# A change to a kernel

A Trainium2 kernel in raw Bass. Each change is traced through the code before it is run; then its result is given, and at the end why.

## The inputs

The reference program's inputs, by name, type and shape:

~~~text
x: float32 [2, 1024, 256]
fside_Bx1x1024x16_0: float32 [2, 1, 256, 16]
cond_1024: float32 [2, 256]
L0_cond_W: float32 [256, 256]
L0_cond_fc_bias: float32 [256]
L0_ffn_router_weight: float32 [256, 16]
L0_ffn_gate_up_proj: float32 [16, 256, 256]
L0_ffn_gate_up_proj_bias: float32 [16, 256]
L0_ffn_down_proj: float32 [16, 128, 256]
L0_ffn_down_proj_bias: float32 [16, 256]
~~~

## The kernel

This version passes the check below. Parts that the changes do not touch are left out, as marked.

~~~python
import math
import concourse.bass as bass
from concourse import mybir
from contextlib import ExitStack
FP32 = mybir.dt.float32
FP32R = mybir.dt.float32r
BF16 = mybir.dt.bfloat16
U32 = mybir.dt.uint32
I32 = mybir.dt.int32
ALU = mybir.AluOpType
ACT = mybir.ActivationFunctionType
AX = mybir.AxisListType
ALPHA, LIMIT = 1.702, 7.0
GLU_MAX = LIMIT / (1.0 + math.exp(-ALPHA * LIMIT))
def adaln_moe_ffn(nc, x, fside, cond, cond_w, fc_bias, router_w, gate_up, gate_up_bias, down, down_bias, out):
    P = 128
    B, S, H = x.shape
    R = fside.shape[3]
    E, _, F2 = gate_up.shape
# ... lines 20 to 22 left out
    NT = T // P
    HC = H // P
    GT = 4
    NG = NT // GT
    GPB = NG // B
# ... lines 28 to 37 stand in the diff
    REGION = T + P
    DUMMY = E * REGION
    XROWS = DUMMY + P
    WCOLS = 1024
# ... lines 42 to 48 stand in the diff
    SKIP = T * TOPK
    x_v = x.rearrange("b (t p) h -> p (b t) h", p=P)
    out_v = out.rearrange("b (t p) h -> p (b t) h", p=P)
    xs = nc.dram_tensor("dispatched", (XROWS, RW), FP32, kind="Internal").ap()
# ... lines 53 to 55 left out
    with ctx:
        def sb(name, shape, dt=FP32):
            return ctx.enter_context(nc.sbuf_tensor(name, shape, dt))
        def sem(name):
            return ctx.enter_context(nc.semaphore(name))
# ... lines 61 to 67 left out
        wgu = {"hi": sb("wgu_hi", [P, E * HC * F2], FP32R), "lo": wgu_raw[:, :].bitcast(FP32R)}
        wd = {"hi": sb("wd_hi", [P, E * H], FP32R), "lo": wd_raw[:, :].bitcast(FP32R)}
# ... lines 70 to 72 left out
        bias_of = sb("bias_of", [P, NB], FP32R)
        pick = sb("pick", [V, P])
# ... lines 75 to 78 left out
        ones_f = sb("ones_f", [V, 1])
        before = sb("before", [V, V])
        before_e = sb("before_e", [V, V])
        iota_e = sb("iota_e", [P, E])
        ebase = sb("ebase", [P, E])
        iota_blk = sb("iota_blk", [V, NB])
        iota_row = sb("iota_row", [V, NB])
        iota_cnt = sb("iota_cnt", [V, 2, NT])
# ... lines 87 to 95 stand in the diff
        fsT = room[0:R, 1, :].rearrange("r (b h) -> r b h", b=B)
        fsTs = room[0:R, 2, :].rearrange("r (b h) -> r b h", b=B)
# ... lines 98 to 102 left out
        top = sb("top", [P, NT, 8])
# ... lines 104 to 106 left out
        gsum = sb("gsum", [P, NG, CLASSES, E], BF16)
# ... lines 108 to 110 left out
        ldif = sb("ldif", [P, NT])
        score = sb("score", [P, TOPK, NT])
# ... lines 113 to 134 stand in the diff
        blk_e = sb("blk_e", [P, NB])
        yg = sb("yg", [P, YG, RW])
        second = sb("second", [P, 4])
        idx = sb("idx", [P, NB], U32)
# ... lines 139 to 150 left out
        bank = [ctx.enter_context(nc.psum_tensor(f"bank{i}", [P, 512], FP32)) for i in range(8)]
        s_ident0 = sem("s_ident0")
        s_ident = sem("s_ident")
        s_const = sem("s_const")
# ... lines 155 to 160 left out
        s_x = [sem(f"s_x{g}") for g in range(NG)]
        s_w = [sem(f"s_w{n}") for n in range(CHUNKS)]
# ... lines 163 to 186 left out
        s_lg = sem("s_lg")
# ... lines 188 to 191 left out
        s_slot = sem("s_slot")
        s_v = sem("s_v")
# ... lines 194 to 200 stand in the diff
        s_size = sem("s_size")
        s_pre = sem("s_pre")
        s_own = sem("s_own")
        s_tab_ps = sem("s_tab_ps")
        s_table = sem("s_table")
        s_blk_e = sem("s_blk_e")
        s_landed = sem("s_landed")
        s_yg = [sem(f"s_yg{n}") for n in range(YG // 2)]
        s_ygT_ps = sem("s_ygT_ps")
# ... lines 210 to 220 left out
        s_stored = [sem(f"s_stored{u}") for u in range(STORES)]
        s_up1 = sem("s_up1")
        s_back = [[sem(f"s_back{g}{h}") for h in range(2)] for g in range(NG)]
        s_score = sem("s_score")
        s_ldif = sem("s_ldif")
        s_sum = sem("s_sum")
        s_out = sem("s_out")
        xT_ps = [bank[c] for c in range(HC)]
        cond_ps = [bank[2 + c] for c in range(HC)]
        lg_ps = bank[4][:, 0:GT * E].rearrange("p (t e) -> p t e", t=GT)
# ... lines 231 to 246 stand in the diff
        dn_ps = [bank[6 + i][:, :].rearrange("p (j h) -> p j h", j=2) for i in range(2)]
        block = ctx.enter_context(nc.Block())
        def need(eng, semaphore, value):
            if value > 0:
                eng.wait_ge(semaphore, value)
        def table_values(engine, row, start, n, top_value):
            return nc.values_load_multi_w_load_instructions(
                row[0:1, start:start + n], engines=[engine], min_val=0, max_val=top_value,
                skip_runtime_bounds_check_because="the table's rows and experts come from counts that sum to "
                                                  "the number of pairs, whatever the inputs")[1]
        halves = [[range(t, t + GT // 2) for t in (g * GT, g * GT + GT // 2)] for g in range(NG)]
        def in_pair(p):
            return min(2, NB - 2 * p)
        SUM_AT = {PAIRS - 5 + n: (n // 2, n % 2) for n in range(NG)}
        STORE_AT = {p + 1: 2 * n for n, p in enumerate(SUM_AT)}
# ... lines 262 to 266 left out
        def _(sp):
# ... lines 268 to 300 left out
            sp.dma_start(xs[DUMMY:XROWS, :].rearrange("(a b) c -> a b c", b=PAD_ROWS), pad[:, :, :]).then_inc(s_dummy, 16)
# ... lines 302 to 311 left out
            sp.wait_ge(s_table, 1)
# ... lines 313 to 316 left out
            def load_blocks(lo, hi):
                rows = table_values(mybir.EngineType.SP, table[0:1, 0, :], lo, hi - lo, XROWS - P)
                for r in range(lo, hi):
                    if r >= YG and r % 4 == 0:
                        sp.wait_ge(s_idx, (r - YG) // 4 + 1)
                    sp.dma_start(yg[:, r % YG, :], xs[bass.ds(rows[r - lo], P), :]).then_inc(s_yg[r % YG // 2], 16)
            rows_landed = sp.value_load(wait_early[0:1, 1:2], min_val=1, max_val=2)
            for g in range(NG - 1):
                sp.wait_ge(s_disp[g], 16 * TOPK * GT)
            sp.wait_ge(s_rows, rows_landed)
            load_blocks(EARLY, SOON)
            sp.wait_ge(s_rows, 2)
# ... lines 329 to 339 left out
            sp.wait_ge(s_landed, 1)
# ... lines 341 to 348 left out
            for u in range(STORES):
                sp.wait_ge(s_stored[u], 16 * sum(in_pair(p) for p in range(u, PAIRS, STORES)))
        @block.gpsimd
        def _(pool):
            nc.gpsimd.memset(ident[:, :], 0.0).then_inc(s_ident0, 1)
            pool.wait_ge(s_ident0, 1)
            nc.gpsimd.affine_select(out=ident[:, :], in_=ident[:, :], compare_op=ALU.not_equal, fill=1.0,
                                    base=0, pattern=[[-1, P]], channel_multiplier=1).then_inc(s_ident, 1)
            nc.gpsimd.memset(pad[:, :, 0:H], 0.0).then_inc(s_pad, 1)
            nc.gpsimd.memset(pad[:, :, H:H + 1], float(SKIP)).then_inc(s_pad, 1)
# ... lines 359 to 363 left out
            iota(iota_e[:, :], pattern=[[1, E]], base=0, channel_multiplier=0).then_inc(s_const, 1)
            iota(ebase[:, :], pattern=[[REGION, E]], base=0, channel_multiplier=0).then_inc(s_const, 1)
            iota(yrow[:, :, H], pattern=[[TOPK * P, NT]], base=0, channel_multiplier=TOPK).then_inc(s_dest, 1)
            pool.wait_ge(s_const, 1)
            nc.gpsimd.affine_select(out=tri[:, :], in_=tri[:, :], compare_op=ALU.is_gt, fill=0.0,
                                    base=0, pattern=[[1, P]], channel_multiplier=-1).then_inc(s_const, 1)
            nc.gpsimd.memset(ones_f[:, :], 1.0).then_inc(s_const, 1)
            nc.gpsimd.memset(before[:, :], 1.0).then_inc(s_const, 1)
            nc.gpsimd.memset(before_e[:, :], 1.0).then_inc(s_const, 1)
            nc.gpsimd.memset(pick[:, :], 0.0).then_inc(s_const, 1)
            nc.gpsimd.memset(gub[:, :].bitcast(FP32), 0.0).then_inc(s_gub0, 1)
            nc.gpsimd.memset(dnb[:, :].bitcast(FP32), 0.0).then_inc(s_dnb0, 1)
# ... lines 376 to 387 stand in the diff
                                    base=0, pattern=[[0, CLASSES], [1, E]], channel_multiplier=-1).then_inc(s_const, 1)
            nc.gpsimd.affine_select(out=late[:, :], in_=late[:, :], compare_op=ALU.is_ge, fill=0.0,
# ... lines 390 to 418 stand in the diff
                for part in range(4):
                    cols = slice(part * WCOLS // 4, (part + 1) * WCOLS // 4)
                    nc.gpsimd.tensor_tensor(chunk((wgu["lo"], wd["lo"]), n)[:, cols],
                                            chunk((wgu_raw, wd_raw), n)[:, cols],
                                            chunk((wgu["hi"], wd["hi"]), n)[:, cols].bitcast(FP32),
                                            ALU.subtract).then_inc(s_wlo_pool, 1)
            pool.wait_ge(s_dest, 1)
            for g in range(NG):
                pool.wait_ge(s_slot, g + 1)
                for h in range(2):
                    pool.wait_ge(s_yn, 2 * g + h + 1)
                    for t in halves[g][h]:
                        for k in range(TOPK):
                            nc.gpsimd.indirect_dma_start(
                                out=xs, out_offset=bass.IndirectOffsetOnAxis(ap=slot[:, t, k:k + 1], axis=0),
# ... lines 434 to 437 left out
            pool.sem_inc(s_rows, 1)
            last_row = pool.to_reg(SKIP - 1)
            for p in range(PAIRS):
                pool.wait_ge(s_idx, p // 2 + 1)
                pool.wait_ge(s_res, p + 1)
                for n in range(2 * p, 2 * p + in_pair(p)):
                    nc.gpsimd.indirect_dma_start(
                        out=rs, out_offset=bass.IndirectOffsetOnAxis(ap=idx[:, n:n + 1], axis=0),
                        in_=res[:, n % RES, :], in_offset=None,
                        bounds_check=last_row, oob_is_err=False).then_inc(s_stored[p % STORES], 16)
        @block.scalar
        def _(act_e):
            act_e.preload_act_table(ACT.Gelu)
            act_e.wait_ge(s_fsT_ps, 1)
            nc.scalar.activation(fsT[:, :, :], bank[4][0:R, :].rearrange("r (b h) -> r b h", b=B),
                                 ACT.Copy).then_inc(s_fsT, 1)
            act_e.wait_ge(s_wT_ps, 1)
            nc.scalar.activation(wT[:, :, :], bank[5][:, :].rearrange("p (c h) -> p c h", c=HC),
                                 ACT.Copy).then_inc(s_wT, 1)
            act_e.wait_ge(s_xT_ps, HC)
            nc.scalar.activation(xT[:, 0, 1, :], xT_ps[1][:, :], ACT.Copy).then_inc(s_xT_act, 1)
            def weights_hi(n):
                act_e.wait_ge(s_w[n], 16)
                nc.scalar.activation(chunk((wgu["hi"], wd["hi"]), n), chunk((wgu_raw, wd_raw), n),
                                     ACT.Copy).then_inc(s_whi, 1)
            def gelu(g, oc):
                act_e.wait_ge(s_cond, g * HC + oc + 1)
                if g >= 2 and oc == 0:
                    act_e.wait_ge(s_yn_ps, 2 * (g - 1))
                nc.scalar.activation(yT[:, g % 2, oc, :], cond_ps[oc][:, :], ACT.Gelu,
                                     bias=cbias[:, g // GPB, oc:oc + 1]).then_inc(s_yT, 1)
            def rows_by_token(g):
                for h in range(2):
                    act_e.wait_ge(s_yn_ps, 2 * g + h + 1)
                    t = g * GT + 2 * h
                    nc.scalar.activation(yrow[:, t:t + 2, 0:H], yn_ps[h], ACT.Copy).then_inc(s_yn, 1)
            def copy_xT(g):
                for c in range(HC):
                    act_e.wait_ge(s_xT_ps, g * HC + c + 1)
# ... lines 477 to 505 stand in the diff
            def load_early(*blocks):
                for r in blocks:
                    act_e.dma_start(yg[:, r, :], xs[bass.ds(rows[r], P), :]).then_inc(s_yg[r // 2], 16)
            def y_hi(p):
                b, n = p % 2, in_pair(p)
                act_e.wait_ge(s_ygT_ps, p + 1)
                need(act_e, s_gu, p - 1)
                nc.scalar.activation(ygT["hi"][:, b, 0:n], ygT_ps[b][:, 0:n], ACT.Copy).then_inc(s_yhi, 1)
            def act_hi(p):
                b, n = p % 2, in_pair(p)
                act_e.wait_ge(s_actT_ps, p + 1)
                need(act_e, s_dn, p - 1)
                nc.scalar.activation(actT["hi"][:, b, 0:n, :], actT_ps[:, 0:n, :], ACT.Copy).then_inc(s_ahi, 1)
            def gelu_sigmoid(p):
                b, n = p % 2, in_pair(p)
                act_e.wait_ge(s_gu, p + 1)
# ... lines 522 to 524 left out
            def copy_res(p):
                b, n = p % 2, in_pair(p)
                act_e.wait_ge(s_dn, p + 1)
# ... lines 528 to 530 left out
            def store_sums(t):
                act_e.wait_ge(s_sum, t + 2)
                act_e.dma_start(out_v[:, t:t + 2, :], x_sb[:, t:t + 2, :]).then_inc(s_out, 16)
# ... lines 534 to 554 left out
            act_e.wait_ge(s_out, 16 * NT // 2)
        @block.tensor
        def _(pe):
# ... lines 558 to 606 left out
            def logits(g):
                pe.wait_ge(s_yT, (g + 1) * HC)
                if g >= 1:
                    pe.wait_ge(s_lg, g)
# ... lines 611 to 625 left out
            def expert_counts(column, groups):
                for n, g in enumerate(groups):
                    nc.tensor.matmul(cnt_ps[:, column:column + 1],
                                     gsum[:, g, :, :].rearrange("p c e -> p (c e)"), ones_b[:, 0:1],
                                     start=(n == 0), stop=(n == len(groups) - 1))
            def ranks(g):
# ... lines 632 to 640 stand in the diff
                nc.tensor.matmul(rank_ps, tri[:, :], multi[:, :, :], start=True, stop=False)
                for q in range(GT - 1):
                    n = GT - 1 - q
                    last = nc.tensor.matmul(rank_ps[:, q + 1:GT, :], ones_b[:, :],
                                            multi[:, q:q + 1, :].broadcast_to([P, n, E]),
                                            start=False, stop=(g == 0 and q == GT - 2))
                for j in range(g):
                    last = nc.tensor.matmul(rank_ps, ones_b[:, :], gsum[:, j, 0:1, :].broadcast_to([P, GT, E]),
                                            start=False, stop=(j == g - 1))
# ... lines 650 to 658 stand in the diff
            side_product(1)
            pe.wait_ge(s_weff, 1)
            cond_product(0, 0)
            cond_product(0, 1)
# ... lines 663 to 697 stand in the diff
                    for c in range(HC):
                        last = nc.tensor.transpose(ygT_ps[p % 2][:, j, c, :], yg[:, (2 * p + j) % YG, c * P:(c + 1) * P],
                                                   ident[:, :])
                last.then_inc(s_ygT_ps, 1)
            def gate_up_product(p):
                pe.wait_ge(s_ylo, p + 1)
                for j in range(in_pair(p)):
                    e = owners[2 * p + j]
                    nc.tensor.matmul(gu_ps[p % 2][:, j, :],
                                     bias_of[:, 2 * p + j:2 * p + j + 1].broadcast_to([P, P]), gub[:, :],
                                     start=True, stop=False)
                    for c in range(HC):
                        for n, (yp, wp) in enumerate(TERMS):
# ... lines 711 to 714 left out
            def transpose_act(p):
                pe.wait_ge(s_act, p + 1)
                need(pe, s_alo, p)
                for j in range(in_pair(p)):
                    last = nc.tensor.transpose(actT_ps[:, j, :], act[:, p % 2, j, :], ident[:, :])
                last.then_inc(s_actT_ps, 1)
            def down_product(p):
                pe.wait_ge(s_alo, p + 1)
                need(pe, s_res, p - 1)
                for j in range(in_pair(p)):
                    e = owners[2 * p + j]
                    nc.tensor.matmul(dn_ps[p % 2][:, j, :],
                                     bias_of[:, 2 * p + j:2 * p + j + 1].broadcast_to([P, P]), dnb[:, :],
                                     start=True, stop=False)
                    for n, (ap, wp) in enumerate(TERMS):
                        last = nc.tensor.matmul(dn_ps[p % 2][:, j, :], actT[ap][:, p % 2, j, :],
# ... lines 731 to 750 stand in the diff
                if p >= 1:
                    transpose_act(p - 1)
                if p == 2:
                    pe.wait_ge(s_wlo, CHUNKS - POOL_CHUNKS)
# ... lines 755 to 757 left out
            down_product(PAIRS - 2)
            transpose_act(PAIRS - 1)
            down_product(PAIRS - 1)
        @block.vector
        def _(dve):
            own_steps = [0]
            def after(ins):
                own_steps[0] += 1
                ins.then_inc(s_v, 1)
                dve.wait_ge(s_v, own_steps[0])
            dve.wait_ge(s_fsT, 1)
            nc.vector.tensor_scalar(fsTs[:, :, :], fsT[:, :, :], 1.0 / (H * R), None, ALU.mult).then_inc(s_fsT, 1)
            def add_side(b):
                dve.wait_ge(s_side_ps, b + 1)
                dve.wait_ge(s_wT, 1)
                nc.vector.tensor_tensor(weff[:, b, :, :], bank[6 + b][:, :].rearrange("p (c h) -> p c h", c=HC),
                                        wT[:, :, :], ALU.add).then_inc(s_weff, 1)
            def split_biases():
                dve.wait_ge(s_eb, 32)
                ups = braw[:, 0, 1:F2:2]
                nc.vector.tensor_scalar(ups, ups, 1.0, None, ALU.add).then_inc(s_ups, 1)
                dve.wait_ge(s_ups, 1)
                nc.vector.tensor_copy(bsplit["hi"][:, :, :], braw[:, :, :]).then_inc(s_bsplit, 1)
                dve.wait_ge(s_bsplit, 1)
                nc.vector.tensor_tensor(bsplit["lo"][:, :, :], braw[:, :, :], bsplit["hi"][:, :, :].bitcast(FP32),
                                        ALU.subtract).then_inc(s_bsplit, 1)
            def weights_lo(*chunks):
                for n in chunks:
                    dve.wait_ge(s_whi, n + 1)
                    nc.vector.tensor_tensor(chunk((wgu["lo"], wd["lo"]), n), chunk((wgu_raw, wd_raw), n),
                                            chunk((wgu["hi"], wd["hi"]), n).bitcast(FP32),
                                            ALU.subtract).then_inc(s_wlo, 1)
            def copy_xT(g):
                for c in range(HC if g else 1):
                    dve.wait_ge(s_xT_ps, g * HC + c + 1)
                    nc.vector.tensor_copy(xT[:, g % 2, c, :], xT_ps[c][:, :]).then_inc(s_xT, 1)
            def choose(g):
                ts = slice(g * GT, (g + 1) * GT)
                dve.wait_ge(s_lg_ps, g + 1)
                nc.vector.tensor_copy(lg[:, ts, :], lg_ps).then_inc(s_lg, 1)
                dve.wait_ge(s_lg, g + 1)
# ... lines 799 to 804 stand in the diff
                if g >= 1:
                    dve.wait_ge(s_rank, g)
                after(nc.vector.tensor_tensor(
                    mask[:, :, :, :], topi[:, ts, 0:TOPK].unsqueeze(3).broadcast_to([P, GT, TOPK, E]),
                    iota_e[:, :].unsqueeze(1).unsqueeze(1).broadcast_to([P, GT, TOPK, E]), ALU.is_equal))
                after(nc.vector.tensor_tensor(multi[:, :, :], mask[:, :, 0, :], mask[:, :, 1, :], ALU.add))
                with nc.allow_low_precision("counts up to 8 are exact"):
                    nc.vector.tensor_reduce(
                        gsum[:, g, :, :],
                        multi[:, :, :].rearrange("p t e -> p e t").unsqueeze(1).broadcast_to([P, CLASSES, E, GT]),
                        axis=AX.X, op=ALU.add).then_inc(s_gsum, 1)
                nc.vector.tensor_copy(yrow[:, ts, H + 1], topi[:, ts, 1])
            def add_region(g):
                dve.wait_ge(s_rank, g + 1)
                after(nc.vector.tensor_tensor(rbase[:, :, :], rank_ps,
                                              ebase[:, :].unsqueeze(1).broadcast_to([P, GT, E]), ALU.add))
            def write_slots(g):
                ts = slice(g * GT, (g + 1) * GT)
                after(nc.vector.tensor_tensor(prod[:, :, :, :], mask[:, :, :, :],
                                              rbase[:, :, :].unsqueeze(2).broadcast_to([P, GT, TOPK, E]), ALU.mult))
                with nc.allow_low_precision("row numbers are integers below 2^24"):
                    nc.vector.tensor_reduce(slot[:, ts, :], prod[:, :, :, :], axis=AX.X, op=ALU.add).then_inc(s_slot, 1)
# ... lines 827 to 830 left out
            copy_xT(0)
            dve.wait_ge(s_bias_in, 16 * (1 + B))
            for b in range(B):
# ... lines 834 to 867 stand in the diff
            after(nc.vector.tensor_copy(cnt[:, 2:3], cnt_ps[:, 2:3]))
# ... lines 869 to 875 stand in the diff
            add_region(3)
            dve.wait_ge(s_pre, 1)
# ... lines 878 to 908 stand in the diff
                nc.vector.tensor_tensor(ygT["lo"][:, b, 0:n], ygT_ps[b][:, 0:n], ygT["hi"][:, b, 0:n].bitcast(FP32),
                                        ALU.subtract).then_inc(s_ylo, 1)
            def act_lo(p):
                b, n = p % 2, in_pair(p)
                dve.wait_ge(s_ahi, p + 1)
                nc.vector.tensor_tensor(actT["lo"][:, b, 0:n, :], actT_ps[:, 0:n, :],
                                        actT["hi"][:, b, 0:n, :].bitcast(FP32), ALU.subtract).then_inc(s_alo, 1)
            def result_rows(p):
                at, end = 2 * p, min(2 * p + 4, NB)
                rows = yg[:, at % YG:at % YG + end - at, :]
                after(nc.vector.tensor_tensor(second[:, 0:end - at], rows[:, :, H + 1], blk_e[:, at:end], ALU.is_equal))
                nc.vector.tensor_tensor(idx[:, at:end], second[:, 0:end - at], rows[:, :, H], ALU.add).then_inc(s_idx, 1)
            def activate(p):
                b, n = p % 2, in_pair(p)
# ... lines 923 to 927 left out
                nc.vector.scalar_tensor_tensor(act[:, b, 0:n], glu[:, b, 0:n], GLU_MAX, up1[:, b, 0:n],
                                               ALU.min, ALU.mult).then_inc(s_act, 1)
            def add_results(g, h):
# ... lines 931 to 934 left out
                for k in range(TOPK):
                    for t in tokens:
                        last = nc.vector.scalar_tensor_tensor(x_sb[:, t, :], back[g][:, t - g * GT, k, :],
                                                              score[:, k, t:t + 1], x_sb[:, t, :], ALU.mult, ALU.add)
                        if k == TOPK - 1:
                            last.then_inc(s_sum, 1)
# ... lines 941 to 952 stand in the diff
                    add_results(*SUM_AT[p])
            act_lo(PAIRS - 1)
            for g in range(NG // 2, NG):
# ... lines 956 to 974 left out
~~~

## The check

Each version is built for the chip and then run in the instruction-level simulator with its race detector on. The run must end, and the outputs must be finite and agree with the reference within bounds. A version can fail by a data race, a semaphore race, a deadlock, NaN or inf, wrong values, a read of memory that it has not written, or a refusal by the build. The simulator fills memory that was never written with NaN and refuses most reads of bytes that still belong to an earlier tile.

## Change 1, to the kernel above

~~~diff
--- before.py
+++ after.py
@@ -28,10 +28,13 @@
     NB = T * TOPK // P + E - 1
     EARLY = 8
     SOON = 16
-    CLASSES = 5
+    CLASSES = 4
+    BOUNDS = 5
+    LATER = NB - EARLY
     V = CLASSES * E
     PARTS_READ = 3
     PAIRS = -(-NB // 2)
+    PAIRS_EARLY = EARLY // 2
     STORES = 4
     YG = 16
     RES = 8
@@ -42,7 +45,7 @@
     GU_CHUNKS = E * HC * F2 // WCOLS
     CHUNKS = GU_CHUNKS + E * H // WCOLS
     POOL_CHUNKS = 2
-    WARM_START, WARM_W, WARM_RANKS, WARM_SIZE, WARM_TABLE, WARM_EXPERTS = 11, 4, 8, 8, 8, 20
+    WARM_START, WARM_W, WARM_RANKS, WARM_SIZE, WARM_TABLE, WARM_EXPERTS = 11, 4, 10, 8, 8, 6
     PARTS = ("hi", "lo")
     RW = H + 2
     PAD_ROWS = 4
@@ -87,9 +90,10 @@
         late = sb("late", [V, CLASSES + 1])
         of_class = sb("of_class", [V, CLASSES + 1])
         upto = sb("upto", [V, PARTS_READ])
-        parts = sb("parts", [V, 2, CLASSES])
-        vcol = sb("vcol", [V, 4])
-        expert, row0, vtmp, vtmp2 = (vcol[:, n:n + 1] for n in range(4))
+        parts = sb("parts", [V, 2, BOUNDS])
+        first_parts = sb("first_parts", [V, 2, 2])
+        vcol = sb("vcol", [V, 3])
+        expert, row0, vtmp = (vcol[:, n:n + 1] for n in range(3))
         pad = sb("pad", [P // PAD_ROWS, PAD_ROWS, RW])
         room = sb("room", [P, 3, 2 * 2 * INTER])
         w_nat = room[:, 0, :].rearrange("p (c i) -> p c i", c=HC)
@@ -113,22 +117,27 @@
         cnt = sb("cnt", [V, NG - 1])
         over = sb("over", [V, 2, NT])
         half = sb("half", [V, 2])
-        bounds = sb("bounds", [V, CLASSES])
-        early, soon, to_half, to_most, all_blocks = (bounds[:, n:n + 1] for n in range(CLASSES))
+        bounds = sb("bounds", [V, BOUNDS])
+        early, soon, to_half, to_most, all_blocks = (bounds[:, n:n + 1] for n in range(BOUNDS))
         room_left = sb("room_left", [V, 1])
         fillable = sb("fillable", [V, 1])
-        pieces = sb("pieces", [V, 2, CLASSES])
+        pieces = sb("pieces", [V, 2, BOUNDS])
+        first_pieces = sb("first_pieces", [V, 2, 2])
+        first = sb("first", [V, 6])
+        first_size, first_low, first_from, first_to, first_base, first_taken = (first[:, n:n + 1] for n in range(6))
+        first_started = sb("first_started", [V, EARLY])
+        first_owner = sb("first_owner", [V, EARLY])
+        first_row = sb("first_row", [V, EARLY])
         size_low = sb("size_low", [V, 2])
         size, low = size_low[:, 0:1], size_low[:, 1:2]
         cexc = sb("cexc", [V, 1])
         cinc = sb("cinc", [V, 1])
         base = sb("base", [V, 1])
-        started = sb("started", [V, NB])
-        owner = sb("owner", [V, NB])
-        rowown = sb("rowown", [V, NB])
+        started = sb("started", [V, LATER])
+        owner = sb("owner", [V, LATER])
+        rowown = sb("rowown", [V, LATER])
         table = sb("table", [1, 2, NB], I32)
         ends = sb("ends", [1, E], I32)
-        early_sum = sb("early_sum", [1, 1])
         wait_early = sb("wait_early", [1, 2], I32)
         filled = sb("filled", [1, PARTS_READ, STORES])
         landed = sb("landed", [1, PARTS_READ, STORES], I32)
@@ -194,7 +203,11 @@
         s_disp = [sem(f"s_disp{g}") for g in range(NG)]
         s_pads = sem("s_pads")
         s_rows = sem("s_rows")
-        s_blocks = sem("s_blocks")
+        s_first_size = sem("s_first_size")
+        s_first_pre = sem("s_first_pre")
+        s_first_own = sem("s_first_own")
+        s_first_ps = sem("s_first_ps")
+        s_first_table = sem("s_first_table")
         s_fill = sem("s_fill")
         s_cap = sem("s_cap")
         s_bounds = sem("s_bounds")
@@ -231,16 +244,22 @@
         rank_ps = bank[5][:, 0:GT * E].rearrange("p (t e) -> p t e", t=GT)
         yn_ps = [bank[6 + i][:, :].rearrange("p (t h) -> p t h", t=2) for i in range(2)]
         cnt_ps = bank[5][0:V, 64:64 + NG - 1]
-        before_ps = bank[5][0:V, 72:73]
+        first_pre_ps = bank[5][0:V, 72:73]
+        first_full_ps = bank[5][0:1, 76:77]
+        first_row_ps = bank[4][0:1, 96:96 + EARLY]
+        first_exp_ps = bank[4][0:1, 104:104 + EARLY]
+        first_blk_e_ps = bank[4][:, 112:112 + EARLY]
+        first_bias_ps = bank[4][:, 120:120 + EARLY]
+        first_taken_ps = bank[4][0:V, 128:129]
         cap_ps = bank[0][0:V, 0:1]
-        early_ps = bank[0][0:1, 4:6]
+        soon_ps = bank[0][0:1, 4:5]
         pre_ps = bank[4][0:V, 64:65]
         ends_ps = bank[4][0:1, 72:72 + E]
-        row_ps = bank[5][0:1, 96:96 + NB]
-        exp_ps = bank[5][0:1, 152:152 + NB]
-        has_ps = bank[5][0:1, 208:208 + PARTS_READ * 2 * PAIRS].rearrange("p (n b) -> p n b", n=PARTS_READ)
-        blk_e_ps = bank[5][:, 360:360 + NB]
-        bias_of_ps = bank[5][:, 416:416 + NB]
+        row_ps = bank[5][0:1, 96:96 + LATER]
+        exp_ps = bank[5][0:1, 152:152 + LATER]
+        has_ps = bank[5][0:1, 208:208 + PARTS_READ * 2 * (PAIRS - PAIRS_EARLY)].rearrange("p (n b) -> p n b", n=PARTS_READ)
+        blk_e_ps = bank[5][:, 360:360 + LATER]
+        bias_of_ps = bank[5][:, 416:416 + LATER]
         ygT_ps = [bank[i][:, :].rearrange("p (j c s) -> p j c s", j=2, c=HC) for i in range(2)]
         gu_ps = [bank[2 + i][:, :].rearrange("p (j f) -> p j f", j=2) for i in range(2)]
         actT_ps = bank[4][:, 0:2 * P].rearrange("p (j s) -> p j s", j=2)
@@ -376,12 +395,13 @@
             nc.gpsimd.memset(late[:, :], 1.0).then_inc(s_const, 1)
             nc.gpsimd.memset(of_class[:, :], 0.0).then_inc(s_const, 1)
             nc.gpsimd.memset(parts[:, :, :], 0.0).then_inc(s_const, 1)
+            nc.gpsimd.memset(first_parts[:, :, :], 0.0).then_inc(s_const, 1)
             iota(iota_blk[:, :], pattern=[[1, NB]], base=0, channel_multiplier=0).then_inc(s_const, 1)
             iota(iota_row[:, :], pattern=[[P, NB]], base=0, channel_multiplier=0).then_inc(s_const, 1)
             iota(iota_cnt[:, 0, :], pattern=[[P, NT]], base=P - 1, channel_multiplier=0).then_inc(s_const, 1)
             iota(iota_cnt[:, 1, :], pattern=[[P, NT]], base=0, channel_multiplier=0).then_inc(s_const, 1)
             iota(expert, pattern=[[0, 1]], base=0, channel_multiplier=1).then_inc(s_const, 1)
-            pool.wait_ge(s_const, 17)
+            pool.wait_ge(s_const, 18)
             nc.gpsimd.affine_select(out=before[:, :], in_=before[:, :], compare_op=ALU.is_gt, fill=0.0,
                                     base=0, pattern=[[1, V]], channel_multiplier=-1).then_inc(s_const, 1)
             nc.gpsimd.affine_select(out=before_e[:, :], in_=before_e[:, :], compare_op=ALU.is_gt, fill=0.0,
@@ -390,29 +410,32 @@
                                     base=0, pattern=[[-E, CLASSES + 1]], channel_multiplier=1).then_inc(s_const, 1)
             for c in range(CLASSES):
                 if c:
-                    pool.wait_ge(s_const, 20 + c)
-                nc.gpsimd.affine_select(out=pick[:, 0:2 * E], in_=pick[:, 0:2 * E], compare_op=ALU.not_equal, fill=1.0,
-                                        base=-c * E, pattern=[[0, 2], [-1, E]],
+                    pool.wait_ge(s_const, 21 + c)
+                nc.gpsimd.affine_select(out=pick[:, :], in_=pick[:, :], compare_op=ALU.not_equal, fill=1.0,
+                                        base=-c * E, pattern=[[0, P // E], [-1, E]],
                                         channel_multiplier=1).then_inc(s_const, 1)
             nc.gpsimd.tensor_tensor(of_class[:, 0:CLASSES], late[:, 0:CLASSES], late[:, 1:CLASSES + 1],
                                     ALU.subtract).then_inc(s_const, 1)
             nc.gpsimd.tensor_scalar(upto[:, :], late[:, CLASSES + 1 - PARTS_READ:CLASSES + 1], -1.0, 1.0,
                                     ALU.mult, ALU.add).then_inc(s_const, 1)
             nc.gpsimd.tensor_tensor(vtmp, late[:, 1:2], late[:, 2:3], ALU.add).then_inc(s_const, 1)
-            nc.gpsimd.tensor_tensor(vtmp2, late[:, 3:4], late[:, 4:5], ALU.add).then_inc(s_const, 1)
-            pool.wait_ge(s_const, 29)
-            nc.gpsimd.tensor_tensor(parts[:, 0, 0:1], of_class[:, 0:1], of_class[:, 2:3], ALU.subtract).then_inc(s_const, 1)
-            nc.gpsimd.tensor_tensor(parts[:, 0, 1:CLASSES], of_class[:, 1:CLASSES], of_class[:, 2:CLASSES + 1],
+            pool.wait_ge(s_const, 28)
+            nc.gpsimd.tensor_scalar(parts[:, 0, 0:1], of_class[:, 1:2], -1.0, None, ALU.mult).then_inc(s_const, 1)
+            nc.gpsimd.tensor_tensor(parts[:, 0, 1:BOUNDS], of_class[:, 0:CLASSES], of_class[:, 1:CLASSES + 1],
                                     ALU.subtract).then_inc(s_const, 1)
-            nc.gpsimd.tensor_tensor(parts[:, 1, 0:1], of_class[:, 1:2], of_class[:, 2:3], ALU.add).then_inc(s_const, 1)
-            nc.gpsimd.tensor_scalar(parts[:, 1, 1:CLASSES], of_class[:, 2:CLASSES + 1], 1.0, None,
+            nc.gpsimd.tensor_tensor(parts[:, 1, 0:1], of_class[:, 0:1], of_class[:, 1:2], ALU.add).then_inc(s_const, 1)
+            nc.gpsimd.tensor_scalar(parts[:, 1, 1:BOUNDS], of_class[:, 1:CLASSES + 1], 1.0, None,
                                     ALU.mult).then_inc(s_const, 1)
-            nc.gpsimd.tensor_tensor(vtmp, vtmp, vtmp2, ALU.add).then_inc(s_const, 1)
-            pool.wait_ge(s_const, 34)
+            nc.gpsimd.tensor_tensor(first_parts[:, 0, 0:1], of_class[:, 0:1], of_class[:, 1:2],
+                                    ALU.subtract).then_inc(s_const, 1)
+            nc.gpsimd.tensor_scalar(first_parts[:, 0, 1:2], of_class[:, 1:2], 1.0, None, ALU.mult).then_inc(s_const, 1)
+            nc.gpsimd.tensor_scalar(first_parts[:, 1, 0:1], of_class[:, 1:2], 1.0, None, ALU.mult).then_inc(s_const, 1)
+            nc.gpsimd.tensor_tensor(vtmp, vtmp, late[:, 3:4], ALU.add).then_inc(s_const, 1)
+            pool.wait_ge(s_const, 36)
             nc.gpsimd.tensor_scalar(vtmp, vtmp, float(-E), None, ALU.mult).then_inc(s_const, 1)
-            pool.wait_ge(s_const, 35)
+            pool.wait_ge(s_const, 37)
             nc.gpsimd.tensor_tensor(expert, expert, vtmp, ALU.add).then_inc(s_const, 1)
-            pool.wait_ge(s_const, 36)
+            pool.wait_ge(s_const, 38)
             nc.gpsimd.tensor_scalar(row0, expert, float(REGION), float(-DUMMY), ALU.mult, ALU.add).then_inc(s_const, 1)
             for n in range(POOL_CHUNKS):
                 pool.wait_ge(s_whi, n + 1)
@@ -477,29 +500,39 @@
                     nc.scalar.activation(xT[:, g % 2, c, :], xT_ps[c][:, :], ACT.Copy).then_inc(s_xT_act, 1)
             weights_hi(0)
             act_e.wait_ge(s_cbias, 1)
-            for g in range(NG):
-                gelu(g, 0)
-                if g == NG - 1:
-                    weights_hi(3 * g)
-                gelu(g, 1)
-                if 1 <= g and g + 1 < NG:
-                    copy_xT(g + 1)
-                weights_hi(3 * g + 1)
-                if g < NG - 1:
-                    rows_by_token(g)
-                    weights_hi(3 * g + 2)
-                    if g + 2 < NG:
-                        weights_hi(3 * g + 3)
-                else:
-                    rows_by_token(g)
-                    weights_hi(3 * g + 2)
+            gelu(0, 0)
+            gelu(0, 1)
+            weights_hi(1)
+            weights_hi(2)
+            rows_by_token(0)
+            weights_hi(3)
+            gelu(1, 0)
+            weights_hi(4)
+            gelu(1, 1)
+            copy_xT(2)
+            weights_hi(5)
+            rows_by_token(1)
+            weights_hi(6)
+            weights_hi(7)
+            gelu(2, 0)
+            weights_hi(8)
+            gelu(2, 1)
+            copy_xT(3)
+            weights_hi(9)
+            rows_by_token(2)
+            weights_hi(10)
+            gelu(3, 0)
+            weights_hi(11)
+            gelu(3, 1)
+            act_e.preload_act_table(ACT.Sigmoid)
+            act_e.wait_ge(s_first_table, 1)
+            rows = table_values(mybir.EngineType.Activation, table[0:1, 0, :], 0, EARLY, XROWS - P)
+            rows_landed = act_e.value_load(wait_early[0:1, 0:1], min_val=1, max_val=2)
+            rows_by_token(3)
             act_e.wait_ge(s_ldif, 1)
             nc.scalar.activation(score[:, 0, :], ldif[:, :], ACT.Sigmoid).then_inc(s_score, 1)
             nc.scalar.activation(score[:, 1, :], ldif[:, :], ACT.Sigmoid, scale=-1.0).then_inc(s_score, 1)
             act_e.preload_act_table(ACT.Gelu_apprx_sigmoid)
-            act_e.wait_ge(s_table, 1)
-            rows = table_values(mybir.EngineType.Activation, table[0:1, 0, :], 0, EARLY, XROWS - P)
-            rows_landed = act_e.value_load(wait_early[0:1, 0:1], min_val=1, max_val=2)
             for g in range(NG // 2):
                 act_e.wait_ge(s_disp[g], 16 * TOPK * GT)
             act_e.wait_ge(s_rows, rows_landed)
@@ -632,9 +665,6 @@
                 pe.wait_ge(s_gsum, g + 1)
                 if g >= 1:
                     pe.wait_ge(s_slot, g)
-                    if g == 2:
-                        pe.wait_ge(s_blocks, 1)
-                        nc.tensor.matmul(before_ps, before_e[:, :], half[:, 0:1], start=True, stop=True)
                     if g == 3:
                         pe.wait_ge(s_fill, 1)
                     expert_counts(g - 1, range(g + 1))
@@ -650,9 +680,19 @@
                 last.then_inc(s_rank, 1)
             def room_for_soon():
                 pe.wait_ge(s_fill, 1)
-                nc.tensor.matmul(cap_ps, before_e[:, :], fillable[:, :], start=True, stop=False)
-                nc.tensor.matmul(cap_ps, of_class[:, 0:1].broadcast_to([V, V]), early, start=False,
-                                 stop=True).then_inc(s_cap, 1)
+                nc.tensor.matmul(cap_ps, before_e[:, :], fillable[:, :], start=True, stop=True).then_inc(s_cap, 1)
+            def first_places():
+                pe.wait_ge(s_first_size, 1)
+                nc.tensor.matmul(first_pre_ps, before[:, :], first_size, start=True, stop=True)
+                nc.tensor.matmul(first_full_ps, of_class[:, 0:1], half[:, 0:1], start=True, stop=True).then_inc(s_first_pre, 1)
+            def first_table():
+                pe.wait_ge(s_lg, NG - 1)
+                pe.wait_ge(s_first_own, 1)
+                nc.tensor.matmul(first_row_ps, ones_f[:, :], first_row[:, :], start=True, stop=True)
+                nc.tensor.matmul(first_exp_ps, expert, first_owner[:, :], start=True, stop=True)
+                nc.tensor.matmul(first_blk_e_ps, expert.broadcast_to([V, P]), first_owner[:, :], start=True, stop=True)
+                nc.tensor.matmul(first_bias_ps, pick[:, :], first_owner[:, :], start=True, stop=True)
+                nc.tensor.matmul(first_taken_ps, pick[:, 0:V], first_taken, start=True, stop=True).then_inc(s_first_ps, 1)
             warm_up(WARM_W, bank[3])
             side_product(0)
             transpose_x(0)
@@ -663,35 +703,45 @@
             transpose_x(1)
             pe.wait_ge(s_router_in, 16)
             pe.wait_ge(s_weff, B)
-            pe.wait_ge(s_const, 37)
+            pe.wait_ge(s_const, 39)
             for g in range(NG):
+                if g == NG - 1:
+                    pe.wait_ge(s_first_table, 1)
                 logits(g)
                 if g == NG - 1:
                     room_for_soon()
                 y_by_token(g)
+                if g == NG - 2:
+                    first_table()
                 if g + 1 < NG:
                     cond_product(g + 1, 0)
                     ranks(g)
                     cond_product(g + 1, 1)
                     if g + 2 < NG:
                         transpose_x(g + 2)
+                    if g == NG - 3:
+                        first_places()
+            owners = {}
+            def load_owners(lo, hi):
+                for r, value in enumerate(table_values(mybir.EngineType.PE, table[0:1, 1, :], lo, hi - lo, E - 1), lo):
+                    owners[r] = value
+            load_owners(0, EARLY)
             warm_up(WARM_RANKS, bank[3])
             ranks(NG - 1)
             warm_up(WARM_SIZE, bank[3])
             pe.wait_ge(s_size, 1)
             nc.tensor.matmul(pre_ps, before[:, :], size, start=True, stop=True)
-            nc.tensor.matmul(early_ps, of_class[:, 0:1], bounds[:, 0:2], start=True, stop=True)
+            nc.tensor.matmul(soon_ps, of_class[:, 0:1], soon, start=True, stop=True)
             nc.tensor.matmul(ends_ps, cnt[:, NG - 2:NG - 1], ident[0:V, 0:E], start=True, stop=True).then_inc(s_pre, 1)
             warm_up(WARM_TABLE, bank[3])
             pe.wait_ge(s_own, 1)
             nc.tensor.matmul(row_ps, ones_f[:, :], rowown[:, :], start=True, stop=True)
             nc.tensor.matmul(exp_ps, expert, owner[:, :], start=True, stop=True)
             for n in range(PARTS_READ):
-                nc.tensor.matmul(has_ps[:, n, 0:NB], upto[:, n:n + 1], owner[:, :], start=True, stop=True)
+                nc.tensor.matmul(has_ps[:, n, 0:LATER], upto[:, n:n + 1], owner[:, :], start=True, stop=True)
             nc.tensor.matmul(blk_e_ps, expert.broadcast_to([V, P]), owner[:, :], start=True, stop=True)
             nc.tensor.matmul(bias_of_ps, pick[:, :], owner[:, :], start=True, stop=True).then_inc(s_tab_ps, 1)
             TERMS = (("hi", "hi"), ("hi", "lo"), ("lo", "hi"))
-            owners = {}
             def transpose_y(p):
                 pe.wait_ge(s_yg[p % (YG // 2)], 32 * (p // (YG // 2)) + 16 * in_pair(p))
                 for j in range(in_pair(p)):
@@ -731,20 +781,17 @@
                                                 wd[wp][:, bass.ds(e * H, H)],
                                                 start=False, stop=(n == len(TERMS) - 1))
                 last.then_inc(s_dn, 1)
-            def load_owners(lo, hi):
-                for r, value in enumerate(table_values(mybir.EngineType.PE, table[0:1, 1, :], lo, hi - lo, E - 1), lo):
-                    owners[r] = value
-            pe.wait_ge(s_table, 1)
-            load_owners(0, 32)
             warm_up(WARM_EXPERTS, bank[3])
             transpose_y(0)
             pe.wait_ge(s_gub, 32)
-            pe.wait_ge(s_blk_e, 1)
             pe.wait_ge(s_wlo, GU_CHUNKS - POOL_CHUNKS)
             pe.wait_ge(s_wlo_pool, 4 * POOL_CHUNKS)
             for p in range(PAIRS):
-                if p and 2 * p % 32 == 0:
-                    load_owners(2 * p, min(2 * p + 32, NB))
+                if p == PAIRS_EARLY:
+                    pe.wait_ge(s_table, 1)
+                    pe.wait_ge(s_blk_e, 1)
+                if p >= PAIRS_EARLY and p % 4 == 0:
+                    load_owners(2 * p, min(2 * p + 8, NB))
                 if p + 1 < PAIRS:
                     transpose_y(p + 1)
                 gate_up_product(p)
@@ -799,6 +846,8 @@
                 for t in range(g * GT, (g + 1) * GT):
                     last = nc.vector.max(top[:, t, :], lg[:, t, :])
                 after(last)
+                if g == NG - 1:
+                    nc.vector.tensor_tensor(ldif[:, :], top[:, :, 0], top[:, :, 1], ALU.subtract).then_inc(s_ldif, 1)
                 for t in range(g * GT, (g + 1) * GT):
                     last = nc.vector.max_index(topi[:, t, :], top[:, t, :], lg[:, t, :])
                 after(last)
@@ -834,34 +883,55 @@
                 last = nc.vector.tensor_tensor(cbias[:, b, :], cnd[:, b, :], fcb[:, :], ALU.add)
             last.then_inc(s_cbias, 1)
             add_side(1)
-            dve.wait_ge(s_const, 37)
+            dve.wait_ge(s_const, 39)
             copy_xT(1)
             choose(0)
             place(0)
             dve.wait_ge(s_yT, 4)
             weights_lo(2, 3)
+            split_biases()
             choose(1)
             place(1)
             def blocks_of(column, out):
                 after(nc.vector.tensor_copy(cnt[:, column:column + 1], cnt_ps[:, column:column + 1]))
                 after(nc.vector.tensor_scalar(over[:, :, :], iota_cnt[:, :, :], cnt[:, column:column + 1], None, ALU.is_lt))
                 return nc.vector.tensor_reduce(out, over[:, :, :], axis=AX.X, op=ALU.add)
-            blocks_of(0, half[:, :]).then_inc(s_blocks, 1)
-            split_biases()
+            after(blocks_of(0, half[:, :]))
+            after(nc.vector.tensor_tensor(first_pieces[:, :, :], first_parts[:, :, :],
+                                          half[:, :].unsqueeze(1).broadcast_to([V, 2, 2]), ALU.mult))
+            nc.vector.tensor_reduce(first[:, 0:2], first_pieces[:, :, :], axis=AX.X, op=ALU.add).then_inc(s_first_size, 1)
+            dve.wait_ge(s_first_size, 1)
+            after(nc.vector.scalar_tensor_tensor(first_low, first_low, float(P), row0, ALU.mult, ALU.add))
             weights_lo(4)
+            dve.wait_ge(s_first_pre, 1)
+            after(nc.vector.tensor_copy(first_from, first_pre_ps))
+            nc.vector.tensor_tensor(first_to, first_from, first_size, ALU.add)
+            nc.vector.scalar_tensor_tensor(first_base, first_from, float(-P), first_low, ALU.mult, ALU.add)
+            nc.vector.tensor_scalar(first_taken, first_from, -1.0, float(EARLY), ALU.mult, ALU.add)
+            after(nc.vector.tensor_scalar(first_started[:, :], iota_blk[:, 0:EARLY], first_from, None, ALU.is_ge))
+            nc.vector.scalar_tensor_tensor(first_taken, first_taken, 0.0, first_size, ALU.max, ALU.min)
+            after(nc.vector.scalar_tensor_tensor(first_owner[:, :], iota_blk[:, 0:EARLY], first_to, first_started[:, :],
+                                                 ALU.is_lt, ALU.mult))
+            nc.vector.scalar_tensor_tensor(first_row[:, :], iota_row[:, 0:EARLY], first_base, first_owner[:, :],
+                                           ALU.add, ALU.mult).then_inc(s_first_own, 1)
+            nc.vector.tensor_scalar(wait_early[:, 0:1], first_full_ps, float(EARLY), 1.0, ALU.is_lt, ALU.add)
             choose(2)
             weights_lo(5)
+            dve.wait_ge(s_first_ps, 1)
+            nc.vector.tensor_scalar(table[0:1, 0, 0:EARLY], first_row_ps, float(DUMMY), None, ALU.add).then_inc(s_rows, 1)
+            nc.vector.tensor_copy(blk_e[:, 0:EARLY], first_blk_e_ps)
+            nc.vector.tensor_copy(bias_of[:, 0:EARLY], first_bias_ps)
+            nc.vector.tensor_copy(early, first_taken_ps)
+            nc.vector.tensor_copy(table[0:1, 1, 0:EARLY], first_exp_ps).then_inc(s_first_table, 1)
             place(2)
             after(blocks_of(1, bounds[:, 2:4]))
-            after(nc.vector.tensor_scalar(room_left[:, :], before_ps, -1.0, float(EARLY), ALU.mult, ALU.add))
-            after(nc.vector.scalar_tensor_tensor(early, room_left[:, :], 0.0, half[:, 0:1], ALU.max, ALU.min))
-            nc.vector.tensor_tensor(fillable[:, :], to_half, early, ALU.subtract).then_inc(s_fill, 1)
+            nc.vector.tensor_scalar(fillable[:, :], to_half, early, 0.0, ALU.subtract, ALU.max).then_inc(s_fill, 1)
             weights_lo(6)
+            weights_lo(7)
             choose(3)
-            nc.vector.tensor_tensor(ldif[:, :], top[:, :, 0], top[:, :, 1], ALU.subtract).then_inc(s_ldif, 1)
             dve.wait_ge(s_cap, 1)
             dve.wait_ge(s_fill, 1)
-            after(nc.vector.tensor_scalar(room_left[:, :], cap_ps, -1.0, float(SOON), ALU.mult, ALU.add))
+            after(nc.vector.tensor_scalar(room_left[:, :], cap_ps, -1.0, float(SOON - EARLY), ALU.mult, ALU.add))
             after(nc.vector.scalar_tensor_tensor(soon, room_left[:, :], 0.0, fillable[:, :], ALU.max, ALU.min))
             nc.vector.scalar_tensor_tensor(to_half, early, soon, half[:, 1:2], ALU.add, ALU.max)
             dve.wait_ge(s_rank, NG)
@@ -869,7 +939,7 @@
             after(nc.vector.tensor_scalar(over[:, 1, :], iota_cnt[:, 1, :], cnt[:, 2:3], None, ALU.is_lt))
             after(nc.vector.tensor_reduce(all_blocks, over[:, 1, :], axis=AX.X, op=ALU.add))
             after(nc.vector.tensor_tensor(pieces[:, :, :], parts[:, :, :],
-                                          bounds[:, :].unsqueeze(1).broadcast_to([V, 2, CLASSES]), ALU.mult))
+                                          bounds[:, :].unsqueeze(1).broadcast_to([V, 2, BOUNDS]), ALU.mult))
             nc.vector.tensor_reduce(size_low[:, :], pieces[:, :, :], axis=AX.X, op=ALU.add).then_inc(s_size, 1)
             dve.wait_ge(s_size, 1)
             after(nc.vector.scalar_tensor_tensor(low, low, float(P), row0, ALU.mult, ALU.add))
@@ -878,31 +948,29 @@
             after(nc.vector.tensor_copy(cexc[:, :], pre_ps))
             nc.vector.tensor_tensor(cinc[:, :], cexc[:, :], size, ALU.add)
             nc.vector.scalar_tensor_tensor(base[:, :], cexc[:, :], float(-P), low, ALU.mult, ALU.add)
-            after(nc.vector.tensor_scalar(started[:, :], iota_blk[:, :], cexc[:, 0:1], None, ALU.is_ge))
-            after(nc.vector.scalar_tensor_tensor(owner[:, :], iota_blk[:, :], cinc[:, 0:1], started[:, :],
+            after(nc.vector.tensor_scalar(started[:, :], iota_blk[:, 0:LATER], cexc[:, 0:1], None, ALU.is_ge))
+            after(nc.vector.scalar_tensor_tensor(owner[:, :], iota_blk[:, 0:LATER], cinc[:, 0:1], started[:, :],
                                                  ALU.is_lt, ALU.mult))
-            nc.vector.scalar_tensor_tensor(rowown[:, :], iota_row[:, :], base[:, 0:1], owner[:, :],
+            nc.vector.scalar_tensor_tensor(rowown[:, :], iota_row[:, 0:LATER], base[:, 0:1], owner[:, :],
                                            ALU.add, ALU.mult).then_inc(s_own, 1)
             write_slots(3)
-            nc.vector.tensor_scalar(wait_early[:, 0:1], early_ps[:, 0:1], float(EARLY), 1.0, ALU.is_lt, ALU.add)
-            after(nc.vector.tensor_reduce(early_sum[:, :], early_ps, axis=AX.X, op=ALU.add))
-            nc.vector.tensor_scalar(wait_early[:, 1:2], early_sum[:, :], float(SOON), 1.0, ALU.is_lt, ALU.add)
+            nc.vector.tensor_scalar(wait_early[:, 1:2], soon_ps, float(SOON - EARLY), 1.0, ALU.is_lt, ALU.add)
             dve.wait_ge(s_tab_ps, 1)
-            nc.vector.tensor_scalar(table[0:1, 0, :], row_ps, float(DUMMY), None, ALU.add).then_inc(s_rows, 1)
+            nc.vector.tensor_scalar(table[0:1, 0, EARLY:], row_ps, float(DUMMY), None, ALU.add)
             nc.vector.tensor_tensor(ends[:, :], ends_ps, ebase[0:1, :], ALU.add)
-            nc.vector.tensor_copy(table[0:1, 1, :], exp_ps).then_inc(s_table, 1)
-            nc.vector.tensor_copy(bias_of[:, :], bias_of_ps)
-            after(nc.vector.tensor_reduce(
-                filled[:, :, :], has_ps.rearrange("p n (i u s) -> p n u i s", u=STORES, s=2)[:, :, :, :, 0],
-                axis=AX.X, op=ALU.add))
-            nc.vector.tensor_copy(blk_e[:, :], blk_e_ps).then_inc(s_blk_e, 1)
-            after(nc.vector.tensor_scalar(filled[:, :, :], filled[:, :, :], 32.0, None, ALU.mult))
-            nc.vector.tensor_copy(landed[:, :, 0:STORES - 1], filled[:, :, 0:STORES - 1])
-            nc.vector.tensor_scalar(landed[:, :, STORES - 1:], filled[:, :, STORES - 1:],
-                                    16.0 * sum(in_pair(p) for p in range(STORES - 1, PAIRS, STORES)), None,
-                                    ALU.min).then_inc(s_landed, 1)
-            weights_lo(7, 8)
-            weights_lo(*range(9, CHUNKS))
+            nc.vector.tensor_copy(table[0:1, 1, EARLY:], exp_ps).then_inc(s_table, 1)
+            nc.vector.tensor_copy(bias_of[:, EARLY:], bias_of_ps)
+            nc.vector.tensor_copy(blk_e[:, EARLY:], blk_e_ps).then_inc(s_blk_e, 1)
+            def stored_blocks():
+                after(nc.vector.tensor_reduce(
+                    filled[:, :, :], has_ps.rearrange("p n (i u s) -> p n u i s", u=STORES, s=2)[:, :, :, :, 0],
+                    axis=AX.X, op=ALU.add))
+                after(nc.vector.tensor_scalar(filled[:, :, :], filled[:, :, :], 32.0, 32.0 * PAIRS_EARLY / STORES,
+                                              ALU.mult, ALU.add))
+                nc.vector.tensor_copy(landed[:, :, 0:STORES - 1], filled[:, :, 0:STORES - 1])
+                nc.vector.tensor_scalar(landed[:, :, STORES - 1:], filled[:, :, STORES - 1:],
+                                        16.0 * sum(in_pair(p) for p in range(STORES - 1, PAIRS, STORES)), None,
+                                        ALU.min).then_inc(s_landed, 1)
             def y_lo(p):
                 b, n = p % 2, in_pair(p)
                 dve.wait_ge(s_yhi, p + 1)
@@ -941,12 +1009,19 @@
                     if k < TOPK - 1:
                         after(last)
             y_lo(0)
+            weights_lo(8)
             for p in range(PAIRS):
                 if p + 1 < PAIRS:
                     y_lo(p + 1)
                 if p % 2 == 0:
                     result_rows(p)
+                if p <= 1:
+                    weights_lo(9 + p)
                 activate(p)
+                if p == 0:
+                    weights_lo(11)
+                if p == 2:
+                    stored_blocks()
                 if p >= 1:
                     act_lo(p - 1)
                 if p in SUM_AT:
~~~

### Trace

1. The hunks in order.
   - Constants: CLASSES becomes 4; BOUNDS, LATER and PAIRS_EARLY are new; warm-up counts change.
   - Buffers: `first_parts`, `first*` and `first_pieces` are added; `started/owner/rowown` narrow to LATER; `vtmp2` and `early_sum` go.
   - Semaphores: `s_blocks` goes; five `s_first_*` come.
   - PSUM: first-table views go in banks 4 and 5; `soon_ps` is `bank[0][0:1, 4:5]`; later views shrink.
   - Pool: constants and `s_const` counts change.
   - ACT: the loop is unrolled; the wait on `s_first_table` precedes `rows_by_token(3)`.
   - PE: `first_places`, `first_table` and an early `load_owners` are added; `s_table` and `s_blk_e` move to p == 4.
   - DVE: the first table is built early, `split_biases` moves, late weight chunks and `stored_blocks` move into the pair loop.

2. Sizes. Four groups, 12 chunks in the unrolled ACT code and `rank_ps` ending at 64 fit E = 16. Then V = 64, NB = 47, LATER = 39, PAIRS = 24. `row_ps` is 96..135, `exp_ps` 152..191, `has_ps` 208 + 3·40 = 328, `blk_e_ps` 360..399, `bias_of_ps` 416..455. None overlap. Column 39 of each `has_ps` part is not written by the table matmuls, but `[..., 0]` over `s` takes even columns only, up to 38. Closed.

3. Do the `s_const` counts hold? The added memset makes 18; three selects make 21. Pick pass c waits 21 + c, and four passes give 25. `of_class`, `upto`, `vtmp` give 28, which is waited. Four `parts`, three `first_parts` and one `vtmp` give 36; then 37, 38, 39. PE and DVE wait 39. `first_parts[:, 1, 1]` stays at its memset zero. Every count matches.

4. Is bank 5 safe around `first_places`? It runs at g = 1 after `s_first_size`, which DVE raises after `place(1)` and the `cnt_ps` read. DVE reads `first_full_ps` after raising `s_first_own`, so that semaphore does not cover the read. The next PE write to bank 5 is `ranks(2)`, which has `pe.wait_ge(s_gsum, g + 1)`, value 3. That increment comes from `choose(2)`, later on DVE's queue, and the Trainium skill gives that queue as strict FIFO. Covered.

5. Bank 4 and `first_table`: `pe.wait_ge(s_lg, NG - 1)` is 3, reached when `choose(2)` has copied `lg_ps`. DVE reads all five views, the last read raising `s_first_table`, and PE waits for it before `logits(3)`. `ends_ps` is read before DVE reaches `activate(0)`, and `transpose_act(0)` waits `s_act`. No collision there.

6. Can the new waits close a cycle? PE at g = 1 waits `s_first_size`; DVE needs `ranks(1)`, already issued, and `split_biases`, which needs only DMA. DVE's `weights_lo(4)` needs ACT's chunk 4 after `gelu(1, 0)`, whose product PE issued at g = 0. `choose(2)` needs `gelu(2, *)`, produced at g = 1. `first_table` needs `s_first_own`, which precedes `choose(2)` on DVE. ACT's wait on `s_first_table` follows `gelu(3, 1)`; DVE needs only PE's `first_table` and chunk 5 for it. `s_wlo` reaches 6 with chunks 2 to 7 before the pair loop; chunks 8, 9, 11, 10 reach 10 before `activate(1)`. No cycle.

7. `s_rows` has two raisers. DVE raises it with the early table row, and Pool after all scatters, which need `s_slot` 4, later on DVE. ACT waits `s_first_table` before using it, so value 1 is always DVE's and value 2 includes Pool's. One meaning per value.

8. DVE's own dependences: `after(first_started)` closes `first_to`, `first_base`, `first_taken`; `after(first_owner)` closes `first_row`. `early` is copied before `place(2)`, which contains `after` waits, so `fillable` sees it. `bias_of` and `blk_e` early columns precede `s_first_table`; later columns are guarded at p == 4. `load_owners` covers 0..8, then 8 blocks every fourth pair, last 40..47. Each block has an owner before use.

9. Which orderings leave with the removed PE lines `pe.wait_ge(s_table, 1)` and `load_owners(0, 32)` before `transpose_y(0)`? `transpose_y(0)` writes `ygT_ps[0]`, all of bank 0, columns 0..511 on all partitions. DVE reads bank 0 for `wait_early[:, 1:2]` from `soon_ps`, column 4 of partition 0. Previously that read was of `early_ps`, also bank 0, and came before `s_table`, so the old PE wait closed it.

10. Does another wait close it now? PE after writing `soon_ps`: raises `s_pre`, warm-up, `pe.wait_ge(s_own, 1)`, table matmuls, `s_tab_ps`, `warm_up(WARM_EXPERTS, bank[3])`, then `transpose_y(0)`. DVE raises `s_own` with `rowown`, then runs `write_slots(3)`, and only then reads `soon_ps`. So `s_own` precedes the read. The only wait inside `transpose_y(0)` is `s_yg[0]` ≥ 32.

11. Does `s_yg[0]` carry the order? Blocks 0 and 1 are loaded by ACT through `load_early`, after `s_first_table`, `s_ldif`, `s_score`'s activations, `s_disp[0]`, `s_disp[1]` and `s_rows` ≥ `rows_landed`. With `rows_landed` 1, DVE's early increment suffices. With 2, Pool's increment also follows `s_pads`, whose DMAs SP issues after `s_table`, so there the `soon_ps` read comes first. `pe.wait_ge(s_gub, 32)`, `s_wlo` and `s_wlo_pool` come after `transpose_y(0)`, and `s_wlo` 6 is reached before the read anyway. The `load_early` calls sit in left-out unchanged lines; with `rows_landed` 1, nothing printed gives them a later DVE event.

12. Consequence: PE's first transpose covers columns 0..127 of bank 0, including column 4, while DVE's read is unordered with it. The Trainium skill on PSUM says a TensorE write and a VectorE read in one bank and quadrant at once raise a collision, and a barrier must be by semaphore. A late read would also take transposed data into `wait_early[1]`.

13. Remaining bank moves: the delayed `has_ps` read at p == 2 is in bank 5, which no printed pair-loop view uses. `cap_ps` in bank 0 is read before `s_size`, hence before PE's `s_own`. These hold.

14. Weighing: the counts, sizes and waits for the first table close. The one open place is bank 0, where the moved `s_table` wait had ordered DVE's read of `soon_ps` before `transpose_y(0)`. The missing order exists on every schedule, though the physical overlap depends on timing. The forecast is a data race there.

Verdict before the run: it fails with a data race (chance of passing: 13 in 100).

### Result

The version failed with a data race.

~~~text
PsumBankConflict: PSUM bank conflict (core 0): DVE READ(bank0) and the earlier PE WRITE(bank0) both use PSUM bank 0, partitions 0-31, and nothing orders them: the earlier instruction is PE instruction #224 and engine DVE is only synchronized with PE instructions through #199.
Prior Instruction I-1675 :  PE Matmult out=[dt.float32@bank0_set+384:[[512, 128], [1, 128]]] in=[dt.float32@ident_set:[[128, 128], [1, 128]], dt.float32@yg_set+386:[[4128, 128], [1, 128]]] start_tensor_calc=True stop_tensor_calc=True is_transpose=True tile_size=(128, 128) tile_position=(0, 0)  update:S[s_ygT_ps]++1
Current Instruction I-3899 : DVE TensorScalarPtr out=[dt.int32@wait_early_set+1:[[2, 1], [1, 1]]] in=[dt.float32@bank0_set+4:[[512, 1], [1, 1]], 8, 1] op0=AluOpType.is_lt reverse0=False op1=AluOpType.add reverse1=False apply_transpose=False is_tensor_scalar_addr=False is_scalar_tensor_tensor=False is_tensor_tensor_scan=False negate_second_output=False 
~~~

## Trying a fix

Steps 9 to 12 found this fault. I-3899 is the DVE read of `soon_ps`, and I-1675, PE instruction #224, a transpose of `transpose_y(0)`. DVE is synchronized only through #199. Reading before `s_own` is raised lets PE's existing wait supply the order without waiting for the full table.

~~~diff
--- before.py
+++ after.py
@@ -946,4 +946,5 @@
             add_region(3)
             dve.wait_ge(s_pre, 1)
+            nc.vector.tensor_scalar(wait_early[:, 1:2], soon_ps, float(SOON - EARLY), 1.0, ALU.is_lt, ALU.add)
             after(nc.vector.tensor_copy(cexc[:, :], pre_ps))
             nc.vector.tensor_tensor(cinc[:, :], cexc[:, :], size, ALU.add)
@@ -955,5 +956,4 @@
                                            ALU.add, ALU.mult).then_inc(s_own, 1)
             write_slots(3)
-            nc.vector.tensor_scalar(wait_early[:, 1:2], soon_ps, float(SOON - EARLY), 1.0, ALU.is_lt, ALU.add)
             dve.wait_ge(s_tab_ps, 1)
             nc.vector.tensor_scalar(table[0:1, 0, EARLY:], row_ps, float(DUMMY), None, ALU.add)
~~~

The read now follows `dve.wait_ge(s_pre, 1)`, so `soon_ps` is written, and precedes the increment of `s_own`, for which PE waits before `transpose_y(0)`. SP still reads `wait_early[0:1, 1:2]` after `s_table`. No count or buffer changes, and no new wait can close a cycle. The remaining risk is a second fault behind the first, in the delayed table reads or in left-out lines; the printed bank uses show none. Chance of passing: 84 in 100.

The patched version passed the check.

The run confirms that the race is gone and that the moved read hides no second fault in the simulator; the patched version was not run on a chip. The patch cures the fault with no new wait. The read now stands ahead of `s_own` and so of PE's table matmuls. A semaphore raised by the read and waited for before `transpose_y(0)` would also do.

## Why change 1 failed

The rule comes from the Trainium skill's PSUM page: TensorE and VectorE must be ordered by semaphore per bank and quadrant, whichever bytes they touch. Before the change, `pe.wait_ge(s_table, 1)` stood ahead of `transpose_y(0)` and protected the read of `early_ps`, also in bank 0.

A run on a chip can go wrong: the skill gives error 1004 and wrong data for overlapping accesses, and a late read takes row data (not run).

The trace in hindsight. Steps 9 to 12 decided it, and they hold: the removed `s_table` wait, `s_own` raised before the read, and, with `rows_landed` 1, `s_yg[0]` carrying no later DVE event.

Recounted: `has_ps` ends at 208 + 120 = 328; `s_const` goes 18, 21, 25, 28, 36, 39; `s_wlo` reaches 6 before the pair loop, from chunks 2 to 7. Step 12 cites the first transpose while the message names the fourth of the same `transpose_y(0)`; both are in bank 0.

Step 2 infers E = 16 from the layout, and step 11 leaves the `load_early` calls to unprinted lines; the message bears out step 11's missing order. The patched version, differing by one moved line, settles the doubts of steps 3 to 8 and 13 for the check.

To carry over. When a change removes a semaphore wait on TensorE or moves it later, list every VectorE or ScalarE access to a PSUM bank that the wait had kept ahead of TensorE's next write to that bank and quadrant. For each, look for another semaphore that is raised by that access or by a later compute instruction of its engine and that TensorE waits for, directly or through other engines' waits, before the write.
